# A change to a kernel

A Trainium2 kernel in raw Bass. Each change is traced through the code before it is run; then its result is given, and at the end why.

## The inputs

The reference program's inputs, by name, type and shape:

~~~text
x: float32 [2, 1024, 256]
cond_64: float32 [2, 64]
mask_BxS_bf1: bool [2, 1024]
L0_cond_wt: float32 [8, 256]
L0_cond_wg: float32 [8, 64]
L0_cond_w_gate: float32 [8, 256, 128]
L0_cond_w_up: float32 [8, 256, 128]
L0_cond_w_down: float32 [8, 128, 256]
L0_cond_sw_gate: float32 [256, 256]
L0_cond_sw_up: float32 [256, 256]
L0_cond_sw_down: float32 [256, 256]
L0_attn_Wq: float32 [256, 256]
L0_attn_bq: float32 [256]
L0_attn_Wk: float32 [256, 256]
L0_attn_bk: float32 [256]
L0_attn_Wv: float32 [256, 256]
L0_attn_bv: float32 [256]
L0_attn_Wo: float32 [256, 256]
L0_attn_bo: float32 [256]
L0_attn_rel_emb: float32 [1023, 16]
L0_cond2_g_norm: float32 [256]
L0_cond2_Wq: float32 [256, 1024]
L0_cond2_Wkv: float32 [256, 128]
L0_cond2_q_scale: float32 [64]
L0_cond2_k_scale: float32 [64]
L0_cond2_null_attn_bias: float32 [16]
L0_cond2_w0: float32 [1, 256]
L0_cond2_b0: float32 [256]
L0_cond2_g0: float32 [256]
L0_cond2_w1: float32 [256, 256]
L0_cond2_b1: float32 [256]
L0_cond2_g1: float32 [256]
L0_cond2_w2: float32 [256, 16]
L0_cond2_b2: float32 [16]
L0_cond2_Wout: float32 [1024, 256]
L0_cond2_g_out: float32 [256]
L0_ffn_ln_g: float32 [256]
L0_ffn_ln_b: float32 [256]
L0_ffn_rW: float32 [256, 8]
L0_ffn_rb: float32 [8]
L0_ffn_W1: float32 [8, 256, 512]
L0_ffn_b1: float32 [8, 512]
L0_ffn_W2: float32 [8, 512, 256]
L0_ffn_b2: float32 [8, 256]
~~~

## The kernel

This version passes the check below. Parts that the changes do not touch are left out, as marked.

~~~python
from contextlib import ExitStack
import concourse.bass as bass
from concourse import mybir
F32 = mybir.dt.float32
F16 = mybir.dt.float16
U32 = mybir.dt.uint32
U8 = mybir.dt.uint8
ALU = mybir.AluOpType
ACT = mybir.ActivationFunctionType
X = mybir.AxisListType.X
P = 128
B, S, H = 2, 1024, 256
T = B * S
TT = T // P
KC = H // P
E = 8
M = 128
NS = 2
GE = E + NS
F = 512
FC = F // P
TC = T // 512
HI, LO = 0, 1
PRODUCTS = ((HI, HI), (HI, LO), (LO, HI))
class Scope:
    def __init__(self, nc, stack, prefix=""):
        self.nc, self.stack, self.prefix = nc, stack, prefix
    def sb(self, name, shape, dt):
        return self.stack.enter_context(self.nc.sbuf_tensor(self.prefix + name, shape, dt))
    def banks(self, name, n, dt=F32):
        return self.stack.enter_context(self.nc.psum_tensor(self.prefix + name, [P, n, 2048 // (4 if dt == F32 else 2)], dt))
    def sem(self, name):
        sem = self.nc.alloc_semaphore(self.prefix + name)
        SEMAPHORES.append(sem)
        return sem
# ... lines 36 to 40 left out
class Chain:
    def __init__(self, eng, sem):
        self.eng, self.sem, self.base, self.n = eng, sem, 0, 0
    def __call__(self, ins):
        self.n += 1
        ins.then_inc(self.sem, 1)
        self.eng.wait_ge(self.sem, self.base + self.n)
def part(i):
    return slice(i, i + 1)
def constants(nc, k):
    with ExitStack() as stack:
# ... lines 52 to 54 left out
        with nc.Block() as block:
            @block.gpsimd
            def _(pool):
                pool.memset(k.ident32[:], 0.0).then_inc(blank, 1)
                pool.memset(k.ones[:], 1.0).then_inc(made, 1)
                pool.iota(k.iota[:], [[1, E]], 0, 0, True).then_inc(made, 1)
# ... lines 61 to 64 left out
                pool.tensor_copy(k.ident16[:], k.ident32[:]).then_inc(made, 1)
# ... lines 66 to 70 left out
def transpose_split(nc, k, src, name, tiles=TT):
    with ExitStack() as stack:
        s = Scope(nc, stack)
        ps = s.banks(name + "_ps", 4)
        turned = s.sem(name + "_turned")
        hi_done = s.sem(name + "_hi_done")
        lo_done = s.sem(name + "_lo_done")
        G = tiles // 2
        with nc.Block() as block:
            @block.tensor
            def _(pe):
                for g in range(G):
                    if g >= 4:
                        pe.wait_ge(lo_done, g - 3)
                    for kc in range(KC):
                        for a in range(2):
                            last = nc.tensor.transpose(ps[:, g % 4, (kc * 2 + a) * P:(kc * 2 + a + 1) * P],
                                                       src[:, 2 * g + a, kc * P:(kc + 1) * P], k.ident32[:])
                    last.then_inc(turned, 1)
            @block.scalar
            def _(act):
                for g in range(G):
                    act.wait_ge(turned, g + 1)
                    nc.scalar.copy(k.zT[:, HI, :, g * 2 * P:(g + 1) * 2 * P],
                                   ps[:, g % 4, :].rearrange("p (c t) -> p c t", c=KC)).then_inc(hi_done, 1)
            @block.vector
            def _(dve):
                for g in range(G):
                    dve.wait_ge(hi_done, g + 1)
                    nc.vector.tensor_tensor(k.zT[:, LO, :, g * 2 * P:(g + 1) * 2 * P],
                                            ps[:, g % 4, :].rearrange("p (c t) -> p c t", c=KC),
                                            k.zT[:, HI, :, g * 2 * P:(g + 1) * 2 * P],
# ... lines 103 to 109 stand in the diff
            self.hi_done = s.sem("weights_hi_done")
            self.lo_done = [s.sem(f"weights_lo_done{i}") for i in range(2)]
    def staged(self, n):
        p, *rest = self.jobs[n][1].shape
        size = rest[0] * (rest[1] if len(rest) == 2 else 1)
        flat = self.stage[0:p, n % self.n, 0:size]
        return flat.rearrange("p (a b) -> p a b", a=rest[0]) if len(rest) == 2 else flat
    def load(self, sp):
        for n, (src, _, _) in enumerate(self.jobs):
            if n >= self.n:
                sp.wait_ge(self.lo_done[n % 2], (n - self.n) // 2 + 1)
            sp.dma_start(self.staged(n), src).then_inc(self.loaded[n % self.n], 16)
    def hi(self, act, last=None):
        end = len(self.jobs) if last is None else min(last + 1, len(self.jobs))
        for n in range(self.begun, end):
# ... lines 125 to 130 stand in the diff
            self.nc.gpsimd.tensor_tensor(lo, self.staged(n), hi, ALU.subtract).then_inc(self.lo_done[0], 1)
    def lo_odd(self, dve):
        for n, (_, hi, lo) in list(enumerate(self.jobs))[1::2]:
            dve.wait_ge(self.hi_done, n + 1)
            self.nc.vector.tensor_tensor(lo, self.staged(n), hi, ALU.subtract).then_inc(self.lo_done[1], 1)
def split_weights(nc, jobs, name, width=4096):
    with ExitStack() as stack:
        s = Scope(nc, stack)
        stage = s.sb(name + "_stage", [P, 2, width], F32)
        loaded = [s.sem(f"{name}_loaded{i}") for i in range(2)]
        hi_done = s.sem(name + "_hi_done")
        lo_done = s.sem(name + "_lo_done")
        def staged(n):
# ... lines 144 to 152 left out
        with nc.Block() as block:
            @block.sync
            def _(sp):
                for n, (src, _, _) in enumerate(jobs):
                    if n >= 2:
                        sp.wait_ge(lo_done, n - 1)
                    sp.dma_start(staged(n), src).then_inc(loaded[n % 2], 16)
            @block.scalar
            def _(act):
                for n, (_, hi, _) in enumerate(jobs):
                    act.wait_ge(loaded[n % 2], 16 * (n // 2 + 1))
                    nc.scalar.copy(hi, staged(n)).then_inc(hi_done, 1)
            @block.vector
            def _(dve):
                for n, (_, hi, lo) in enumerate(jobs):
                    dve.wait_ge(loaded[n % 2], 16 * (n // 2 + 1))
                    dve.wait_ge(hi_done, n + 1)
                    nc.vector.tensor_tensor(lo, staged(n), hi, ALU.subtract).then_inc(lo_done, 1)
def routing(nc, k, name, wr, gate, rb, scale, finish, W):
    with ExitStack() as stack:
        s = Scope(nc, stack)
        ps = s.banks(name + "_ps", 2)
        L = s.sb(name + "_L", [P, TT, E], F32)
        pm = s.sb(name + "_pm", [P, TT, E], F32)
        mask2 = s.sb(name + "_mask2", [P, TT, E], F32)
        best = s.sb(name + "_best", [P, TT, 8], F32)
        idx = s.sb(name + "_idx", [P, TT, 8], U32)
        idxf = s.sb(name + "_idxf", [P, TT, 8], F32)
        col = s.sb(name + "_col", [P, 4, TT], F32)
        gsb = s.sb(name + "_g", [B, 64], F32)
        wsb = s.sb(name + "_w", [E, 64], F32)
        gT = s.sb(name + "_gT", [64, B, P], F32)
        wT = s.sb(name + "_wT", [64, E], F32)
        rbr = s.sb(name + "_rb", [1, E], F32)
        ones32 = s.sb(name + "_ones", [1, P], F32)
        loaded = s.sem(name + "_loaded")
        turned = s.sem(name + "_turned")
        ready = s.sem(name + "_rows_ready")
        logits = s.sem(name + "_logits")
        centred = s.sem(name + "_centred")
        exps = s.sem(name + "_exps")
        steps = s.sem(name + "_steps")
        with nc.Block() as block:
            @block.sync
            def _(sp):
                if gate:
                    sp.dma_start(gsb[:], gate[0]).then_inc(loaded, 16)
                    sp.dma_start(wsb[:], gate[1]).then_inc(loaded, 16)
                else:
                    sp.dma_start(rbr[:], rb.rearrange("(a e) -> a e", a=1)).then_inc(loaded, 16)
                    sp.wait_ge(loaded, 16)
            @block.tensor
            def _(pe):
                if gate:
                    pe.wait_ge(loaded, 32)
                    nc.tensor.transpose(ps[0:64, 1, 0:B], gsb[:], k.ident32[0:B, 0:B])
                    nc.tensor.transpose(ps[0:64, 1, 16:16 + E], wsb[:], k.ident32[0:E, 0:E]).then_inc(turned, 1)
# ... lines 210 to 224 left out
                last.then_inc(logits, 1)
            @block.scalar
            def _(act):
                act.wait_ge(centred, 1)
                nc.scalar.activation(L[:], L[:], ACT.Exp).then_inc(exps, 1)
            @block.vector
            def _(dve):
                link = Chain(dve, steps)
                if gate:
                    dve.wait_ge(turned, 1)
                    link(nc.vector.tensor_copy(gT[:], ps[0:64, 1, 0:B].unsqueeze(2).broadcast_to([64, B, P])))
                    nc.vector.tensor_copy(wT[:], ps[0:64, 1, 16:16 + E]).then_inc(ready, 1)
                else:
                    nc.vector.memset(ones32[:], 1.0).then_inc(ready, 1)
                wide = lambda c: col[:, c, :].unsqueeze(2).broadcast_to([P, TT, E])
                dve.wait_ge(logits, 1)
# ... lines 241 to 243 left out
                nc.vector.tensor_tensor(L[:], L[:], wide(0), ALU.subtract).then_inc(centred, 1)
                dve.wait_ge(exps, 1)
# ... lines 246 to 248 left out
                for tt in range(TT):
                    nc.vector.max(best[:, tt, :], L[:, tt, :]).then_inc(steps, 1)
                link.n += TT
                dve.wait_ge(steps, link.n)
                for tt in range(TT):
                    nc.vector.max_index(idx[:, tt, :], best[:, tt, :], L[:, tt, :]).then_inc(steps, 1)
                link.n += TT
                dve.wait_ge(steps, link.n)
                link(nc.vector.tensor_copy(idxf[:], idx[:]))
                lane = k.iota[:].unsqueeze(1).broadcast_to([P, TT, E])
# ... lines 259 to 270 left out
def expert_weight(W, e, t):
    if isinstance(e, int):
        return W[:, e, t:t + 1]
    return W[:].rearrange("p e t -> p (e t)")[:, bass.ds(e * TT + t, 1)]
def load_rows(nc, src, rows, name, jobs=(), arrived=None):
    with ExitStack() as stack:
        s = Scope(nc, stack, name + "_")
        loaded = s.sem("loaded") if arrived is None else arrived
        weights = WeightJobs(nc, s, jobs, 4)
        with nc.Block() as block:
            @block.sync
            def _(sp):
                sp.dma_start(rows[:], src.rearrange("b (t p) h -> p (b t) h", p=P)).then_inc(loaded, 16)
                weights.load(sp)
                if arrived is None:
                    sp.wait_ge(loaded, 16)
            @block.scalar
            def _(act):
                weights.hi(act)
            @block.gpsimd
            def _(pool):
                weights.lo_even(pool)
            @block.vector
            def _(dve):
                weights.lo_odd(dve)
def store_rows(nc, rows, out):
    with ExitStack() as stack:
        stored = Scope(nc, stack).sem("rows_stored")
        with nc.Block() as block:
            @block.sync
# ... lines 301 to 333 stand in the diff
        pg = s.banks("gate_ps", 2)
        pu = s.banks("up_ps", 2)
        py = s.banks("down_ps", 4)
        small = s.sb("gate_small", [P, 2, 512], F32)
        leaky = s.sb("gate_leaky", [P, 2, 512], F32)
        prod = s.sb("gate_prod", [P, 2, 512], F32)
        parts = s.sb("gate_parts", [P, 2, 2, 512], F16)
        hid_ready = s.sem("hid_ready")
        small_ready = s.sem("small_ready")
        leaky_ready = s.sem("leaky_ready")
        prod_ready = s.sem("prod_ready")
        hi_ready = s.sem("prod_hi_ready")
# ... lines 346 to 352 stand in the diff
                pe.sem_inc(down_ready, 8)
                def hidden(e, c):
                    n = TC * e + c
                    pe.wait_ge(prod_ready, n + 1)
                    for bank, w in ((pg, wg), (pu, wu)):
                        i = 0
                        for a, b in PRODUCTS:
                            for kc in range(KC):
                                last = nc.tensor.matmul(bank[:, c % 2, :], block_col(w[:, a, kc], e, M),
                                                        k.zT[:, b, kc, c * 512:(c + 1) * 512],
                                                        start=(i == 0), stop=(i == 5))
                                i += 1
                    last.then_inc(hid_ready, 1)
                def down(e, c):
# ... lines 367 to 369 left out
                    for j in range(4):
                        pe.wait_ge(down_free, 4 * n + j + 1)
                        for i, (a, b) in enumerate(PRODUCTS):
# ... lines 373 to 375 left out
                def block_of(e, following):
                    for c in range(TC):
                        if c + 1 < TC:
                            hidden(e, c + 1)
                        elif following is not None:
# ... lines 381 to 383 left out
                with pe.Fori(0, GE - 1) as e:
                    block_of(e, e + 1)
                block_of(GE - 1, None)
            @block.scalar
            def _(act):
                with act.Fori(0, GE) as e:
                    for c in range(TC):
# ... lines 391 to 395 left out
                        act.wait_ge(down_ready, 4 * n + 4)
                        nc.scalar.copy(parts[:, c % 2, HI, :], prod[:, c % 2, :]).then_inc(hi_ready, 1)
            @block.gpsimd
            def _(pool):
                pool.sem_inc(lo_ready, 2)
                with pool.Fori(0, GE) as e:
                    for c in range(TC):
                        n = TC * e + c
                        pool.wait_ge(hi_ready, n + 1)
                        nc.gpsimd.tensor_tensor(parts[:, c % 2, LO, :], prod[:, c % 2, :],
                                                parts[:, c % 2, HI, :], ALU.subtract).then_inc(lo_ready, 1)
            @block.vector
# ... lines 408 to 415 stand in the diff
                    nc.vector.tensor_tensor(leaky[:, c % 2, :], pg[:, c % 2, :], small[:, c % 2, :],
                                            ALU.max).then_inc(leaky_ready, 1)
                    dve.wait_ge(leaky_ready, n + 1)
                    dve.wait_ge(lo_ready, n + 1)
                    nc.vector.tensor_tensor(prod[:, c % 2, :], pu[:, c % 2, :], leaky[:, c % 2, :],
                                            ALU.mult).then_inc(prod_ready, 1)
                def weigh(e, c):
                    n = TC * e + c
                    for j in range(4):
                        t = 4 * c + j
                        dve.wait_ge(down_ready, 8 + 4 * n + j + 1)
                        nc.vector.scalar_tensor_tensor(out=acc[:, t, :], in0=py[:, j, 0:H],
                                                       scalar=expert_weight(W, e, t), in1=acc[:, t, :],
                                                       op0=ALU.mult, op1=ALU.add).then_inc(down_free, 1)
                def block_of(e, following):
                    for c in range(TC):
                        if c + 1 < TC:
                            product(e, c + 1)
                        elif following is not None:
# ... lines 435 to 437 left out
                with dve.Fori(0, GE - 1) as e:
                    block_of(e, e + 1)
                block_of(GE - 1, None)
NH = 16
D = H // NH
RT = S // P
LB = 32
QT = P // LB
REL = 1023
RK = 2 * 3 * D
# ... lines 448 to 454 left out
def turned_weights(nc, k, jobs, name):
    with ExitStack() as stack:
        s = Scope(nc, stack)
        ps = s.banks(name + "_wturn_ps", len(jobs))
        rows = s.sb(name + "_wturn_rows", [P, len(jobs), KC, H], F32)
        loaded = s.sem(name + "_wturn_loaded")
        turned = s.sem(name + "_wturn_turned")
        hi_done = s.sem(name + "_wturn_hi_done")
        with nc.Block() as block:
            @block.sync
            def _(sp):
                for n, (src, _) in enumerate(jobs):
                    sp.dma_start(rows[:, n], src.rearrange("(c p) d -> p c d", p=P)).then_inc(loaded, 16)
            @block.tensor
            def _(pe):
                pe.wait_ge(loaded, 16 * len(jobs))
                for n in range(len(jobs)):
                    for dc in range(KC):
                        for ec in range(KC):
                            last = nc.tensor.transpose(ps[:, n, dc * H + ec * P:dc * H + (ec + 1) * P],
                                                       rows[:, n, ec, dc * P:(dc + 1) * P], k.ident32[:])
                    last.then_inc(turned, 1)
            @block.scalar
            def _(act):
                for n, (_, w) in enumerate(jobs):
                    act.wait_ge(turned, n + 1)
                    nc.scalar.copy(w[:, HI], ps[:, n, :].rearrange("p (c e) -> p c e", c=KC)).then_inc(hi_done, 1)
            @block.vector
            def _(dve):
                for n, (_, w) in enumerate(jobs):
                    dve.wait_ge(hi_done, n + 1)
                    nc.vector.tensor_tensor(w[:, LO], ps[:, n, :].rearrange("p (c e) -> p c e", c=KC),
                                            w[:, HI], ALU.subtract)
def queries_keys(nc, k, jobs, parts, stored, rel):
    with ExitStack() as stack:
        s = Scope(nc, stack)
        ps = s.banks("proj_ps", 4)
        bias = s.sb("proj_bias", [P, 2, KC], F32)
        full = s.sb("proj_full", [P, 4, 512], F32)
        loaded = s.sem("proj_loaded")
# ... lines 495 to 497 left out
        hi_done = s.sem("proj_hi_done")
        lo_done = s.sem("proj_lo_done")
        steps = [(j, ec, c) for j in range(2) for ec in range(KC) for c in range(TC)]
        with nc.Block() as block:
            @block.sync
            def _(sp):
# ... lines 504 to 507 left out
                for j, (_, _, _, dst) in enumerate(jobs):
                    sp.wait_ge(lo_done, 8 * (j + 1))
                    sp.wait_ge(hi_done, 8 * (j + 1))
# ... lines 511 to 514 left out
            def _(pool):
                rel.gpsimd(pool)
# ... lines 517 to 531 left out
            def _(act):
                act.wait_ge(scaled, 2)
                for n, (j, ec, c) in enumerate(steps):
                    act.wait_ge(ready, n + 1)
                    if n >= 4:
                        act.wait_ge(lo_done, n - 3)
                    nc.scalar.activation(full[:, n % 4, :], ps[:, n % 4, :], ACT.Identity,
                                         bias=bias[:, j, ec:ec + 1], scale=jobs[j][2]).then_inc(full_ready, 1)
            @block.vector
            def _(dve):
                dve.wait_ge(loaded, 32)
                for j in range(2):
                    nc.vector.tensor_scalar(bias[:, j, :], bias[:, j, :], jobs[j][2], None, ALU.mult).then_inc(scaled, 1)
                rel.vector(dve)
                for n, (j, ec, c) in enumerate(steps):
                    dve.wait_ge(full_ready, n + 1)
                    cols = slice(c * 512, (c + 1) * 512)
                    nc.vector.tensor_copy(parts[:, j, HI, ec, cols], full[:, n % 4, :]).then_inc(hi_done, 1)
                    dve.wait_ge(hi_done, n + 1)
                    nc.vector.tensor_tensor(parts[:, j, LO, ec, cols], full[:, n % 4, :],
                                            parts[:, j, HI, ec, cols], ALU.subtract).then_inc(lo_done, 1)
def values(nc, k, wv, bv, V, stored):
    with ExitStack() as stack:
        s = Scope(nc, stack)
        ps = s.banks("v_ps", 4)
        bias = s.sb("v_bias", [P, H], F32)
        full = s.sb("v_full", [P, 4, H], F32)
        loaded = s.sem("v_loaded")
        ready = s.sem("v_ready")
        full_ready = s.sem("v_full_ready")
        hi_done = s.sem("v_hi_done")
        lo_done = s.sem("v_lo_done")
        heads = lambda t: t.rearrange("p (h d) -> p h d", d=D)
        with nc.Block() as block:
            @block.sync
            def _(sp):
                sp.dma_start(bias[:], bv.rearrange("(a d) -> a d", a=1).broadcast_to([P, H])).then_inc(loaded, 16)
                sp.wait_ge(stored, 64)
            @block.gpsimd
            def _(pool):
                pool.memset(V[:, :, :, 2 * D:2 * D + 1], 1.0)
# ... lines 573 to 585 left out
            def _(act):
                for t in range(TT):
                    act.wait_ge(full_ready, t + 1)
                    nc.scalar.copy(V[:, t, :, 0:D], heads(full[:, t % 4, :])).then_inc(hi_done, 1)
# ... lines 590 to 603 left out
class RelativeRows:
    WRAP = 512
    def __init__(self, nc, k, s, rel, RS, half, quarter):
        self.nc, self.k, self.rel, self.RS, self.half, self.quarter = nc, k, rel, RS, half, quarter
        self.ps = s.banks("rel_ps", 2)
        self.rows = s.sb("rel_rows", [P, 8, D], F32)
        self.full = s.sb("rel_full", [D, 2048], F32)
        self.parts = s.sb("rel_parts", [D, 2, 2048], F16)
        self.loaded = s.sem("rel_loaded")
        self.turned = s.sem("rel_turned")
        self.cleared = s.sem("rel_cleared")
        self.steps = s.sem("rel_steps")
        self.placed = s.sem("rel_placed")
        self.masks = s.sem("rel_masks")
    def sync(self, sp):
        rel, rows, parts, RS = self.rel, self.rows, self.parts, self.RS
# ... lines 620 to 634 left out
    def gpsimd(self, pool):
        quarter, half, masks = self.quarter, self.half, self.masks
# ... lines 637 to 639 left out
        for l, group in enumerate(FOUR):
            rows = quarter[:, l:l + 1]
# ... lines 642 to 660 left out
    def vector(self, dve):
        nc, full, parts, WRAP = self.nc, self.full, self.parts, self.WRAP
        link = Chain(dve, self.steps)
        dve.wait_ge(self.turned, 1)
        turned_rows = self.ps[0:D].rearrange("p a b -> p (a b)")
        end = WRAP + REL
# ... lines 667 to 669 left out
        link.n = 3
# ... lines 671 to 676 left out
def relative_attention(nc, k, qd, kd, Q, KT, RS, half, quarter, V, o):
    with ExitStack() as stack:
        s = Scope(nc, stack, "rel_")
        pm = s.banks("max_ps", 2)
# ... lines 681 to 700 left out
        turned = s.sem("top_turned")
# ... lines 702 to 714 left out
        with nc.Block() as block:
# ... lines 716 to 741 left out
            def _(pe):
# ... lines 743 to 767 left out
                def turn(n, u):
                    pe.wait_ge(raw_free, RT * n + RT + 2)
                    pe.wait_ge(row_ready, n + 1)
                    for c in range(QT):
                        last = nc.tensor.transpose(ptop[:, 0, c * P:(c + 1) * P], top[:, u % 2, c * P:(c + 1) * P],
                                                   k.ident16[:])
                    last.then_inc(turned, 1)
# ... lines 775 to 883 left out
            def _(dve):
                dve.sem_inc(raw_free, 2)
                dve.sem_inc(out_done, 1)
                def lay(n, u, i, t):
# ... lines 888 to 901 left out
                    last = nc.vector.tensor_tensor(
# ... lines 903 to 962 left out
def output_rows(nc, k, w, bias, dst, name, tiles=TT, add=True, arrived=None):
    with ExitStack() as stack:
        s = Scope(nc, stack)
        ps = s.banks(name + "_ps", 4)
        row = s.sb(name + "_bias", [P, H], F32)
        loaded = s.sem(name + "_loaded")
# ... lines 969 to 973 left out
            def _(sp):
                sp.dma_start(row[:], bias.rearrange("(a d) -> a d", a=1).broadcast_to([P, H])).then_inc(loaded, 16)
# ... lines 976 to 1001 left out
QH, QD = 16, 64
# ... lines 1003 to 1005 left out
PAD = P
TL = PAD + S
VW = QD + 1
def row_of(v):
    return v.rearrange("(a d) -> a d", a=1)
def layer_norm(nc, src, dst, n, gain, shift, name, silu=False, jobs=(), gain_rows=None):
    with ExitStack() as stack:
        s = Scope(nc, stack, name + "_")
        rows = s.sb("rows", [P, 2, H], F32) if gain_rows is None else gain_rows
# ... lines 1015 to 1019 left out
        loaded = s.sem("loaded")
        steps = s.sem("steps")
# ... lines 1022 to 1029 left out
        weights = WeightJobs(nc, s, jobs, 4)
        G = n // 4
        of = lambda g: slice(4 * g, 4 * g + 4)
        wide = lambda i: rows[:, i, :].unsqueeze(1).broadcast_to([P, 4, H])
        with nc.Block() as block:
            @block.sync
            def _(sp):
                for i, x in enumerate(params):
                    sp.dma_start(rows[:, i, :], row_of(x).broadcast_to([P, H])).then_inc(loaded, 16)
                weights.load(sp)
            @block.gpsimd
            def _(pool):
                weights.lo_even(pool)
# ... lines 1043 to 1088 left out
def position_rows(nc, w0, b0, dst):
    with ExitStack() as stack:
        s = Scope(nc, stack, "pos_")
        rows = s.sb("rows", [P, 2, H], F32)
        pos = s.sb("distance", [P, RT], F32)
        loaded = s.sem("loaded")
# ... lines 1095 to 1097 left out
            def _(sp):
                sp.dma_start(rows[:, 0, :], w0.broadcast_to([P, H])).then_inc(loaded, 16)
                sp.dma_start(rows[:, 1, :], row_of(b0).broadcast_to([P, H])).then_inc(loaded, 16)
            @block.gpsimd
            def _(pool):
                pool.iota(pos[:], [[P, RT]], 0, 1, True).then_inc(counted, 1)
            @block.vector
            def _(dve):
                dve.wait_ge(loaded, 32)
                dve.wait_ge(counted, 1)
                for c in range(RT):
                    nc.vector.scalar_tensor_tensor(out=dst[:, c, :], in0=rows[:, 0, :], scalar=pos[:, c:c + 1],
                                                   in1=rows[:, 1, :], op0=ALU.mult, op1=ALU.add)
def bias_table(nc, k, w2, b2, q_scale, k_scale, null_bias, table, null_d, table_d, copied, early, nb):
    with ExitStack() as stack:
        s = Scope(nc, stack, "table_")
        ps = s.banks("ps", 2)
        col = s.sb("col", [QH, 8], F32)
        scales = s.sb("scales", [QH, 2, QD], F32)
        loaded = s.sem("loaded")
        rooted = s.sem("rooted")
        ready = s.sem("ready")
        steps = s.sem("steps")
# ... lines 1121 to 1137 left out
            def _(pe):
                for c in range(2):
                    i = 0
                    for a, b in PRODUCTS:
                        for kc in range(KC):
                            last = nc.tensor.matmul(ps[0:QH, c, :], w2[:, a, kc, :], k.zT[:, b, kc, c * 512:(c + 1) * 512],
                                                    start=(i == 0), stop=(i == 5))
                            i += 1
                last.then_inc(ready, 1)
# ... lines 1147 to 1165 left out
            def _(act):
                act.wait_ge(steps, 3)
                nc.scalar.activation(col[:, 4:5], col[:, 2:3], ACT.Sqrt, scale=64.0).then_inc(rooted, 1)
                act.wait_ge(steps, 10)
                act.wait_ge(early_loaded, 16 * (len(early) + 1))
                act.dma_start(table_d, table[:]).then_inc(copied, 16)
def causal_operands(nc, k, wq, wkv, srow, nk, nb, m8, q_d, KT, V, V32, side, null, copied):
    with ExitStack() as stack:
# ... lines 1174 to 1210 left out
        steps = s.sem("steps")
        unit_ready = s.sem("unit_ready")
        hi_done = s.sem("hi_done")
        lo_done = s.sem("lo_done")
# ... lines 1215 to 1217 left out
        turned = s.sem("turned")
# ... lines 1219 to 1221 left out
        with nc.Block() as block:
            @block.sync
            def _(sp):
                for t in range(TT):
                    sp.wait_ge(q_moved, 2 * (t + 1))
                    sp.dma_start(q_d[:, :, t * P:(t + 1) * P].rearrange("h p t -> p h t"), QT[:, t % 3]).then_inc(stored[t % 3], 16)
                for i in range(3):
                    sp.wait_ge(stored[i], 16 * len(range(i, TT, 3)))
                sp.wait_ge(copied, 16)
# ... lines 1231 to 1250 left out
            def _(pe):
# ... lines 1252 to 1271 left out
                def turn(t):
# ... lines 1273 to 1438 left out
def causal_attention(nc, k, table_d, q_d, KT, V, V32, side, null, nv, o):
    with ExitStack() as stack:
# ... lines 1441 to 1464 left out
        steps = s.sem("steps")
# ... lines 1466 to 1468 left out
        with nc.Block() as block:
            @block.sync
            def _(sp):
                sp.dma_start(nvrow[:], nv.broadcast_to([P, QD])).then_inc(nv_loaded, 16)
                sp.wait_ge(nv_loaded, 16)
                with sp.Fori(0, HP) as g:
                    for u in range(2):
                        n0 = 4 * g + 2 * u
                        sp.wait_ge(sum_ready, SUMS + NP * (n0 - 2))
                        src = bass.AP(tensor=table_d.tensor, offset=(2 * g + u) * TL + PAD - (P - 1), ap=[[1, P], [1, S]])
# ... lines 1479 to 1567 left out
            def _(dve):
                dve.sem_inc(sum_ready, SUMS)
                dve.sem_inc(pv_free, 2)
                def taken(n, i):
# ... lines 1572 to 1593 left out
                def norm(n, g, v, i):
# ... lines 1595 to 1597 left out
                    acc = pv[:, 2 * n_par(v):2 * n_par(v) + 2, 0:4 * VW].rearrange("p a (t c) -> p a t c", c=VW)
# ... lines 1599 to 1641 left out
def causal_output(nc, k, o, w, dst):
    with ExitStack() as stack:
        s = Scope(nc, stack, "causal_out_")
        pt = s.banks("turn_ps", 4)
        ps = s.banks("ps", 2)
        oT = s.sb("oT", [P, 2, 2, 8, P], F16)
        turned = s.sem("turned")
        hi_done = s.sem("hi_done")
        lo_done = s.sem("lo_done")
        ready = s.sem("ready")
        copied = s.sem("copied")
        with nc.Block() as block:
            @block.tensor
            def _(pe):
                def turn(t):
                    for c in range(2):
                        n = 2 * t + c
                        if n >= 4:
                            pe.wait_ge(lo_done, n - 3)
                        for i in range(4):
                            x = (4 * c + i) * P
                            last = nc.tensor.transpose(pt[:, n % 4, i * P:(i + 1) * P], o[:, t, x:x + P], k.ident32[:])
                        last.then_inc(turned, 1)
# ... lines 1665 to 1679 left out
            def _(act):
                for n in range(2 * TT):
                    t, c = n // 2, n % 2
                    act.wait_ge(turned, n + 1)
                    if t >= 2:
                        act.wait_ge(ready, t - 1)
                    nc.scalar.copy(oT[:, t % 2, HI, 4 * c:4 * c + 4, :],
                                   pt[:, n % 4, :].rearrange("p (c t) -> p c t", t=P)).then_inc(hi_done, 1)
# ... lines 1688 to 1702 left out
    jobs = []
    for kc in range(KC):
# ... lines 1705 to 1713 left out
def gelu_operands(nc, k, b1, b2, W, b1T, x):
    with ExitStack() as stack:
# ... lines 1716 to 1718 left out
        rows = s.sb("b1_rows", [E * FC, P], F32)
# ... lines 1720 to 1722 left out
        loaded = s.sem("loaded")
# ... lines 1724 to 1732 left out
        with nc.Block() as block:
            @block.sync
            def _(sp):
                sp.dma_start(rows[:], b1.rearrange("e (c p) -> (e c) p", p=P)).then_inc(loaded, 16)
                sp.dma_start(b2r[:], b2).then_inc(loaded, 16)
# ... lines 1738 to 1756 left out
            def _(act):
                act.wait_ge(loaded, 32)
                nc.scalar.copy(b2s[:, HI, :], b2r[:]).then_inc(b2_hi, 1)
                act.wait_ge(w_turned, 1)
                nc.scalar.copy(WT[:, HI, :], pt[0:E].rearrange("p a b -> p (a b)")).then_inc(w_hi, 1)
            @block.vector
            def _(dve):
# ... lines 1764 to 1770 left out
                for n in range(TT // 2):
                    dve.wait_ge(ready, n + 1)
                    pair = x[:, 2 * n:2 * n + 2, :]
                    nc.vector.tensor_tensor(pair, pb[:, n % 4, :].rearrange("p (t h) -> p t h", h=H), pair,
                                            ALU.add).then_inc(added, 1)
def gelu_experts(nc, k, w1, w2, b1T, W, acc):
    with ExitStack() as stack:
        s = Scope(nc, stack, "gelu_")
        ph = s.banks("hid_ps", FC)
        py = s.banks("down_ps", 4)
# ... lines 1781 to 1790 left out
        with nc.Block() as block:
# ... lines 1792 to 1845 left out
            def _(pool):
                pool.sem_inc(lo_ready, 8)
                with pool.Fori(0, E) as e:
                    for c in range(TC):
                        for f in range(FC):
                            m = FC * (TC * e + c) + f
                            pool.wait_ge(hi_ready, m + 1)
                            nc.gpsimd.tensor_tensor(parts[:, c % 2, LO, f, :], full[:, c % 2, f, :],
                                                    parts[:, c % 2, HI, f, :], ALU.subtract).then_inc(lo_ready, 1)
            @block.vector
            def _(dve):
# ... lines 1857 to 1866 left out
                def weigh(e, c):
                    n = TC * e + c
                    for j in range(4):
                        t = 4 * c + j
                        dve.wait_ge(down_ready, 8 + 4 * n + j + 1)
                        nc.vector.scalar_tensor_tensor(out=acc[:, t, :], in0=py[:, j, 0:H],
                                                       scalar=expert_weight(W, e, t), in1=acc[:, t, :],
                                                       op0=ALU.mult, op1=ALU.add).then_inc(down_free, 1)
# ... lines 1875 to 1895 left out
        def _(dve):
            for t in range(TT):
                nc.vector.tensor_tensor(dst[:, t, :], dst[:, t, :], src[:, t, :], ALU.add)
def build(nc, a, out):
    with ExitStack() as stack:
        s = Scope(nc, stack)
        SEMAPHORES.clear()
        class Kept:
            ident32 = s.sb("ident32", [P, P], F32)
# ... lines 1905 to 1907 left out
            iota = s.sb("iota", [P, E], F32)
            acc = s.sb("acc_rows", [P, TT, H], F32)
        k = Kept
        constants(nc, k)
        with ExitStack() as inner:
            g = Scope(nc, inner)
            k.zT = g.sb("xT", [P, 2, KC, T], F16)
            wg = g.sb("wg", [P, 2, KC, GE, M], F16)
            wu = g.sb("wu", [P, 2, KC, GE, M], F16)
            wd = g.sb("wd", [P, 2, GE, H], F16)
            wr = g.sb("wr", [P, 2, KC, E], F16)
            W = g.sb("W", [P, GE, TT], F32)
            jobs = []
            for w, name, shared in ((wg, "L0_cond_w_gate", "L0_cond_sw_gate"), (wu, "L0_cond_w_up", "L0_cond_sw_up")):
                for kc in range(KC):
                    jobs.append((a[name][:, kc * P:(kc + 1) * P, :].rearrange("e p m -> p e m"),
                                 w[:, HI, kc, 0:E, :], w[:, LO, kc, 0:E, :]))
                    jobs.append((a[shared][kc * P:(kc + 1) * P, :].rearrange("p (e m) -> p e m", e=NS),
                                 w[:, HI, kc, E:GE, :], w[:, LO, kc, E:GE, :]))
            jobs.append((a["L0_cond_w_down"].rearrange("e m h -> m e h"), wd[:, HI, 0:E, :], wd[:, LO, 0:E, :]))
# ... lines 1928 to 1937 stand in the diff
            g = Scope(nc, inner)
            qd = nc.dram_tensor("query_parts", (2, H, T), F16, kind="Internal").ap()
            kd = nc.dram_tensor("key_parts", (2, H, T), F16, kind="Internal").ap()
            V = g.sb("V", [P, TT, NH, 2 * D + 1], F16)
            RS = g.sb("RS", [RK, 2, RW], F16)
            quarter = g.sb("quarter", [RK, 4], F16)
            half = g.sb("half", [RK, 2], F16)
            with ExitStack() as first:
                f = Scope(nc, first)
                k.zT = f.sb("yT", [P, 2, KC, T], F16)
                transpose_split(nc, k, k.acc, "y")
                wq, wk, wv = (f.sb(n, [P, 2, KC, H], F16) for n in ("wq", "wk", "wv"))
                turned_weights(nc, k, [(a["L0_attn_Wq"], wq), (a["L0_attn_Wk"], wk), (a["L0_attn_Wv"], wv)], "qkv")
                parts = f.sb("proj_parts", [P, 2, 2, KC, T], F16)
                stored = f.sem("proj_stored")
                with ExitStack() as rows:
                    rel = RelativeRows(nc, k, Scope(nc, rows), a["L0_attn_rel_emb"], RS, half, quarter)
# ... lines 1955 to 1957 left out
            with ExitStack() as main:
                f = Scope(nc, main)
                Q = f.sb("Q", [RK, NH, QB * P], F16)
                KT = f.sb("KT", [RK, B, NH // 2, S], F16)
                relative_attention(nc, k, qd, kd, Q, KT, RS, half, quarter, V, k.acc[:].rearrange("p t h -> p (t h)"))
# ... lines 1963 to 1973 left out
        with ExitStack() as inner:
            g = Scope(nc, inner)
            q_d = nc.dram_tensor("unit_queries", (QH, P, T), F16, kind="Internal").ap()
            table_d = nc.dram_tensor("bias_tables", (QH, TL), F32, kind="Internal").ap()
# ... lines 1978 to 2026 left out
        with ExitStack() as inner:
# ... lines 2028 to 2030 left out
            wr = g.sb("f_wr", [P, 2, KC, E], F16)
            b1T = g.sb("f_b1T", [P, E * FC], F32)
            W = g.sb("f_W", [P, E, TT], F32)
# ... lines 2034 to 2070 left out
~~~

## The check

Each version is built for the chip and then run in the instruction-level simulator with its race detector on. The run must end, and the outputs must be finite and agree with the reference within bounds. A version can fail by a data race, a semaphore race, a deadlock, NaN or inf, wrong values, a read of memory that it has not written, or a refusal by the build. The simulator fills memory that was never written with NaN and refuses most reads of bytes that still belong to an earlier tile.

## Change 1, to the kernel above

~~~diff
--- before.py
+++ after.py
@@ -103,7 +103,7 @@
                                             ALU.subtract).then_inc(lo_done, 1)
 class WeightJobs:
     def __init__(self, nc, s, jobs, buffers=2):
-        self.nc, self.jobs, self.begun, self.n = nc, jobs, 0, buffers
+        self.nc, self.jobs, self.begun, self.taken, self.n = nc, jobs, 0, 0, buffers
         if jobs:
             self.stage = s.sb("weight_stage", [P, buffers, 2048], F32)
             self.loaded = [s.sem(f"weights_loaded{i}") for i in range(buffers)]
@@ -125,6 +125,13 @@
             act.wait_ge(self.loaded[n % self.n], 16 * (n // self.n + 1))
             self.nc.scalar.copy(self.jobs[n][1], self.staged(n)).then_inc(self.hi_done, 1)
         self.begun = max(self.begun, end)
+    def lo(self, dve, last=None):
+        end = len(self.jobs) if last is None else min(last + 1, len(self.jobs))
+        for n in range(self.taken, end):
+            _, hi, lo = self.jobs[n]
+            dve.wait_ge(self.hi_done, n + 1)
+            self.nc.vector.tensor_tensor(lo, self.staged(n), hi, ALU.subtract).then_inc(self.lo_done[n % 2], 1)
+        self.taken = max(self.taken, end)
     def lo_even(self, pool):
         for n, (_, hi, lo) in list(enumerate(self.jobs))[0::2]:
             pool.wait_ge(self.hi_done, n + 1)
@@ -301,33 +308,161 @@
             def _(sp):
                 sp.dma_start(out.rearrange("b (t p) h -> p (b t) h", p=P), rows[:]).then_inc(stored, 16)
                 sp.wait_ge(stored, 16)
-def gated_router_weights(nc, k, wt, wr, W):
+def arrive_and_route(nc, k, src, x, jobs, wt, gate, wr, W, acc):
     with ExitStack() as stack:
-        s = Scope(nc, stack)
-        ps = s.banks("wt_ps", 1)
-        rows = s.sb("wt_rows", [E, H], F32)
-        loaded = s.sem("wt_loaded")
-        turned = s.sem("wt_turned")
-        hi_done = s.sem("wt_hi_done")
+        s = Scope(nc, stack, "in_")
+        ps = s.banks("turn_ps", 4)
+        pr = s.banks("router_ps", 2)
+        weights = WeightJobs(nc, s, jobs, 4)
+        wrows = s.sb("router_rows", [E, H], F32)
+        gsb = s.sb("gate_rows", [B, 64], F32)
+        wsb = s.sb("gate_weights", [E, 64], F32)
+        gT = s.sb("gate_T", [64, B, P], F32)
+        wT = s.sb("gate_weights_T", [64, E], F32)
+        half = s.sb("gate_logits", [P, B, E], F32)
+        L = s.sb("L", [P, TT, E], F32)
+        pm = s.sb("pm", [P, TT, E], F32)
+        mask2 = s.sb("mask2", [P, TT, E], F32)
+        best = s.sb("best", [P, TT, 8], F32)
+        idx = s.sb("idx", [P, TT, 8], U32)
+        idxf = s.sb("idxf", [P, TT, 8], F32)
+        col = s.sb("col", [P, 4, TT], F32)
+        x_loaded = [s.sem(f"x_loaded{c}") for c in range(4)]
+        small_loaded = s.sem("small_loaded")
+        small_turned = s.sem("small_turned")
+        gate_ready = s.sem("gate_rows_ready")
+        gate_made = s.sem("gate_logits_made")
+        turned = s.sem("x_turned")
+        hi_done = s.sem("x_hi_done")
+        lo_done = s.sem("x_lo_done")
+        router_hi = s.sem("router_hi_done")
+        router_ready = s.sem("router_ready")
+        logits = s.sem("logits")
+        centred = s.sem("centred")
+        exps = s.sem("exps")
+        steps = s.sem("steps")
+        G = TT // 2
         with nc.Block() as block:
             @block.sync
             def _(sp):
-                sp.dma_start(rows[:], wt).then_inc(loaded, 16)
+                for c in range(4):
+                    sp.dma_start(x[:, 4 * c:4 * c + 4, :], src.rearrange("b (t p) h -> p (b t) h", p=P)[:, 4 * c:4 * c + 4, :])\
+                        .then_inc(x_loaded[c], 16)
+                weights.load(sp)
             @block.tensor
             def _(pe):
-                pe.wait_ge(loaded, 16)
+                def turn(g):
+                    if g % 2 == 0:
+                        pe.wait_ge(x_loaded[g // 2], 16)
+                    if g >= 4:
+                        pe.wait_ge(lo_done, g - 3)
+                    for kc in range(KC):
+                        for a in range(2):
+                            last = nc.tensor.transpose(ps[:, g % 4, (kc * 2 + a) * P:(kc * 2 + a + 1) * P],
+                                                       x[:, 2 * g + a, kc * P:(kc + 1) * P], k.ident32[:])
+                    last.then_inc(turned, 1)
+                pe.wait_ge(small_loaded, 48)
                 for kc in range(KC):
-                    last = nc.tensor.transpose(ps[:, 0, kc * E:(kc + 1) * E], rows[:, kc * P:(kc + 1) * P],
-                                               k.ident32[0:E, 0:E])
-                last.then_inc(turned, 1)
+                    nc.tensor.transpose(pr[:, 1, kc * E:(kc + 1) * E], wrows[:, kc * P:(kc + 1) * P], k.ident32[0:E, 0:E])
+                nc.tensor.transpose(pr[0:64, 1, 32:32 + B], gsb[:], k.ident32[0:B, 0:B])
+                nc.tensor.transpose(pr[0:64, 1, 48:48 + E], wsb[:], k.ident32[0:E, 0:E]).then_inc(small_turned, 1)
+                turn(0)
+                turn(1)
+                pe.wait_ge(gate_ready, 2)
+                pe.wait_ge(router_ready, 1)
+                for b in range(B):
+                    last = nc.tensor.matmul(pr[:, 1, 64 + b * E:64 + (b + 1) * E], gT[:, b, :], wT[:], start=True, stop=True)
+                last.then_inc(gate_made, 1)
+                for g in range(2, G):
+                    turn(g)
+                for tt in range(TT):
+                    pe.wait_ge(lo_done, tt // 2 + 1)
+                    i = 0
+                    for a, b in PRODUCTS:
+                        for kc in range(KC):
+                            last = nc.tensor.matmul(pr[:, 0, tt * E:(tt + 1) * E], k.zT[:, a, kc, tt * P:(tt + 1) * P],
+                                                    wr[:, b, kc, :], start=(i == 0), stop=(i == 5))
+                            i += 1
+                last.then_inc(logits, 1)
+            @block.scalar
+            def _(act):
+                act.dma_start(wrows[:], wt).then_inc(small_loaded, 16)
+                act.dma_start(gsb[:], gate[0]).then_inc(small_loaded, 16)
+                act.dma_start(wsb[:], gate[1]).then_inc(small_loaded, 16)
+                for g in range(G):
+                    act.wait_ge(turned, g + 1)
+                    nc.scalar.copy(k.zT[:, HI, :, g * 2 * P:(g + 1) * 2 * P],
+                                   ps[:, g % 4, :].rearrange("p (c t) -> p c t", c=KC)).then_inc(hi_done, 1)
+                weights.hi(act, 3)
+                act.wait_ge(centred, 1)
+                nc.scalar.activation(L[:], L[:], ACT.Exp).then_inc(exps, 1)
+                weights.hi(act)
+            @block.gpsimd
+            def _(pool):
+                pool.memset(acc[:], 0.0)
+                pool.memset(W[:, E:GE, :], 1.0)
             @block.vector
             def _(dve):
-                nc.vector.memset(W[:, E:GE, :], 1.0)
-                turned_w = ps[:, 0, 0:KC * E].rearrange("p (c e) -> p c e", c=KC)
-                dve.wait_ge(turned, 1)
-                nc.vector.tensor_copy(wr[:, HI, :, :], turned_w).then_inc(hi_done, 1)
-                dve.wait_ge(hi_done, 1)
-                nc.vector.tensor_tensor(wr[:, LO, :, :], turned_w, wr[:, HI, :, :], ALU.subtract)
+                turned_w = pr[:, 1, 0:KC * E].rearrange("p (c e) -> p c e", c=KC)
+                dve.wait_ge(small_turned, 1)
+                nc.vector.tensor_copy(wr[:, HI, :, :], turned_w).then_inc(router_hi, 1)
+                nc.vector.tensor_copy(gT[:], pr[0:64, 1, 32:32 + B].unsqueeze(2).broadcast_to([64, B, P])).then_inc(gate_ready, 1)
+                nc.vector.tensor_copy(wT[:], pr[0:64, 1, 48:48 + E]).then_inc(gate_ready, 1)
+                dve.wait_ge(router_hi, 1)
+                nc.vector.tensor_tensor(wr[:, LO, :, :], turned_w, wr[:, HI, :, :], ALU.subtract).then_inc(router_ready, 1)
+                link = Chain(dve, steps)
+                def lo_part(g):
+                    dve.wait_ge(hi_done, g + 1)
+                    nc.vector.tensor_tensor(k.zT[:, LO, :, g * 2 * P:(g + 1) * 2 * P],
+                                            ps[:, g % 4, :].rearrange("p (c t) -> p c t", c=KC),
+                                            k.zT[:, HI, :, g * 2 * P:(g + 1) * 2 * P],
+                                            ALU.subtract).then_inc(lo_done, 1)
+                for g in range(3):
+                    lo_part(g)
+                dve.wait_ge(gate_made, 1)
+                link(nc.vector.tensor_scalar(half[:], pr[:, 1, 64:64 + B * E].rearrange("p (b e) -> p b e", b=B),
+                                             0.5, None, ALU.mult))
+                for g in range(3, G):
+                    lo_part(g)
+                weights.lo(dve, 1)
+                wide = lambda c: col[:, c, :].unsqueeze(2).broadcast_to([P, TT, E])
+                dve.wait_ge(logits, 1)
+                for b in range(B):
+                    rows = slice(b * RT, (b + 1) * RT)
+                    nc.vector.scalar_tensor_tensor(
+                        out=L[:, rows, :], in0=pr[:, 0, 0:TT * E].rearrange("p (t e) -> p t e", e=E)[:, rows, :], scalar=0.5,
+                        in1=half[:, b, :].unsqueeze(1).broadcast_to([P, RT, E]), op0=ALU.mult, op1=ALU.add)\
+                        .then_inc(steps, 1)
+                link.n += B
+                dve.wait_ge(steps, link.n)
+                link(nc.vector.tensor_reduce(col[:, 0, :], L[:], X, ALU.max))
+                nc.vector.tensor_tensor(L[:], L[:], wide(0), ALU.subtract).then_inc(centred, 1)
+                weights.lo(dve, 3)
+                dve.wait_ge(exps, 1)
+                link(nc.vector.tensor_reduce(col[:, 1, :], L[:], X, ALU.add))
+                link(nc.vector.reciprocal(col[:, 2, :], col[:, 1, :]))
+                link(nc.vector.tensor_tensor(L[:], L[:], wide(2), ALU.mult))
+                for tt in range(TT):
+                    nc.vector.max(best[:, tt, :], L[:, tt, :]).then_inc(steps, 1)
+                link.n += TT
+                weights.lo(dve, 5)
+                dve.wait_ge(steps, link.n)
+                for tt in range(TT):
+                    nc.vector.max_index(idx[:, tt, :], best[:, tt, :], L[:, tt, :]).then_inc(steps, 1)
+                link.n += TT
+                weights.lo(dve, 7)
+                dve.wait_ge(steps, link.n)
+                link(nc.vector.tensor_copy(idxf[:], idx[:]))
+                lane = k.iota[:].unsqueeze(1).broadcast_to([P, TT, E])
+                link(nc.vector.tensor_tensor(pm[:], lane, idxf[:, :, 0:1].broadcast_to([P, TT, E]), ALU.is_equal))
+                link(nc.vector.tensor_tensor(mask2[:], lane, idxf[:, :, 1:2].broadcast_to([P, TT, E]), ALU.is_equal))
+                link(nc.vector.tensor_tensor(pm[:], pm[:], mask2[:], ALU.add))
+                link(nc.vector.tensor_tensor(pm[:], pm[:], L[:], ALU.mult))
+                link(nc.vector.tensor_reduce(col[:, 3, :], pm[:], X, ALU.add))
+                link(nc.vector.tensor_scalar(col[:, 3, :], col[:, 3, :], 1e-20, None, ALU.add))
+                link(nc.vector.reciprocal(col[:, 2, :], col[:, 3, :]))
+                link(nc.vector.tensor_tensor(W[:, 0:E, :].rearrange("p e t -> p t e"), pm[:], wide(2), ALU.mult))
+                weights.lo(dve)
 def gated_experts(nc, k, wg, wu, wd, W, acc):
     with ExitStack() as stack:
         s = Scope(nc, stack)
@@ -346,7 +481,6 @@
         lo_ready = s.sem("prod_lo_ready")
         down_ready = s.sem("down_ready")
         down_free = s.sem("down_banks_free")
-        cleared = s.sem("acc_cleared")
         with nc.Block() as block:
             @block.tensor
             def _(pe):
@@ -408,8 +542,6 @@
             def _(dve):
                 dve.sem_inc(prod_ready, 2)
                 dve.sem_inc(down_free, 4)
-                nc.vector.memset(acc[:], 0.0).then_inc(cleared, 1)
-                dve.wait_ge(cleared, 1)
                 def product(e, c):
                     n = TC * e + c
                     dve.wait_ge(small_ready, n + 1)
@@ -1928,10 +2060,7 @@
             jobs.append((a["L0_cond_sw_down"].rearrange("(e m) h -> m e h", e=NS), wd[:, HI, E:GE, :], wd[:, LO, E:GE, :]))
             with ExitStack() as first:
                 x = Scope(nc, first).sb("x_rows", [P, TT, H], F32)
-                load_rows(nc, a["x"], x, "x", jobs)
-                transpose_split(nc, k, x, "x")
-            gated_router_weights(nc, k, a["L0_cond_wt"], wr, W)
-            routing(nc, k, "gated_router", wr, (a["cond_64"], a["L0_cond_wg"]), None, 0.5, (1e-20, ALU.add), W)
+                arrive_and_route(nc, k, a["x"], x, jobs, a["L0_cond_wt"], (a["cond_64"], a["L0_cond_wg"]), wr, W, k.acc)
             gated_experts(nc, k, wg, wu, wd, W, k.acc)
         end_of_part(nc)
         with ExitStack() as inner:
~~~

### Trace

1. Hunks in order.
- `WeightJobs.__init__`: adds the counter `taken`.
- New method `lo`: DVE subtracts, waiting on `hi_done` and incrementing `lo_done[n % 2]`.
- `gated_router_weights` gives way to `arrive_and_route`: 4 banks `turn_ps`, 2 banks `router_ps`, small SBUF tiles, 17 named semaphores plus those of `WeightJobs`. SP, PE, ACT, Pool and DVE all take part.
- `gated_experts`: loses `cleared`, the DVE memset of `acc` and its wait.
- `build`: four calls become one, with `x` still allocated.

2. Space. PSUM takes 4 + 2 = 6 of 8 banks. In SBUF the stage is 4 × 2048 × 4 = 32 KiB and `x` is 16 KiB, as `load_rows` already had together. The added small tiles come to roughly 6 KiB. `acc`, `zT`, `wg`, `wu` and `wd` total about 62 KiB. This is far below the limit of about 208 KiB.

3. Weight staging. The visible list makes four jobs each for `wg` and `wu`, and two for `wd`: 10 jobs. The largest is 8 × 256 = 2048 elements, exactly the stage width. `load` issues jobs 0 to 3 freely. Job 4 waits for `lo_done[0]` ≥ 1 (job 0), job 5 for `lo_done[1]` ≥ 1 (job 1), job 8 for `lo_done[0]` ≥ 3 (job 4) and job 9 for `lo_done[1]` ≥ 3 (job 5). `lo` increments `self.lo_done[n % 2]`, so the parity matches. It first waits for `hi_done` ≥ n + 1, so the ACT read of the slot is also ordered before the reload. Each slot has its own `loaded` semaphore, and its second load is issued only after its first was consumed, which heeds the DMA warning about sharing a semaphore in flight.

4. Can the split order between ACT and DVE deadlock? ACT does eight x copies, `weights.hi(act, 3)`, the Exp, then `weights.hi(act)`. DVE `weights.lo(dve, 1)` needs jobs 0 and 1, which ACT copies before waiting on `centred`. `weights.lo(dve, 3)` also needs only copies made before that wait. `centred` is incremented before this second call, so ACT can proceed. After `exps`, `weights.lo(dve, 5)` needs jobs 4 and 5; their loads need jobs 0 and 1 subtracted, which is done. Jobs 6 and 7 need 2 and 3; jobs 8 and 9 need 4 and 5. Every dependency precedes its wait in program order, so no cycle exists.

5. The x path. SP sends four chunks, each with its own semaphore. `turn(0)` waits for `x_loaded[0]` and reads rows 0 and 1; `turn(1)` reads rows 2 and 3, in the same chunk. `turn(6)` waits for `x_loaded[3]` and reads rows 12 and 13, and `turn(7)` reads rows 14 and 15. At g = 4 bank 0 is reused after `lo_done` ≥ 1; g = 7 reuses bank 3 after `lo_done` ≥ 4. DVE increments after `hi_done` g + 1, so ACT and DVE have both left the bank. ACT waits for `turned` before reading, and DVE waits for ACT, so no two engines share a bank at once.

6. Does the gate section close a loop with `for g in range(3)` on DVE? PE issues the small transposes and turns 0 and 1, then waits for `gate_ready` 2 and `router_ready` 1. DVE produces both before its first `lo_part`; its only earlier waits are `small_turned` and its own `router_hi`. PE then issues the gate matmuls and continues to `turn(2)`, so `hi_done` reaches 3 and DVE finishes `lo_part(2)`. `gate_made` is already independent of it. `turn(4)` to `turn(7)` need `lo_done` 1 to 4: the first three precede the gate wait, and the fourth comes from `lo_part(3)` after it. The path advances to `lo_done` = 8.

7. Bank 1 of `router_ps`. Columns 0:16, 32:34 and 48:56 hold transposes, and 64:80 hold gate logits. The last transpose raises `small_turned`; the Trainium skill's TensorE page says matmuls complete in program order, so all are landed. DVE's reads end at `gate_ready` 2 and `router_ready` 1. Only then does PE write 64:80 in the same bank. `start=True` there clears written bits, not data, and both matmuls are one-step groups. DVE reads 64:80 after `gate_made`; PE never returns to bank 1.

8. Bank 0 of `router_ps`. PE writes 16 groups of six matmuls. Group tt waits for `lo_done` tt // 2 + 1: tt = 0 needs 1, tt = 9 needs 5, tt = 15 needs 8. Those increments follow both halves of `zT`. Groups run one after another, so a later start flag cannot spoil an open sum; the skill's PSUM page says only bits are cleared. DVE reads bank 0 after `logits`, while earlier DVE reads of bank 1 are in a different bank. `wr` is complete at `router_ready`, which PE waited for.

9. Operand legality. The gate matmul has K = 64, stationary [64, 128], moving [64, 8], output [128, 8]. The `scalar_tensor_tensor` has one PSUM tensor, `pr`, and one SBUF tensor, `half`; the PSUM page permits a single PSUM tensor input on VectorE. Its slices rows 0:8 and 8:16 match `B` = 2 and `RT` = 8. Pool touches only SBUF `acc` and `W`. Names `RT`, `half`, `best` and `k.iota` are all defined before execution.

10. DVE read-after-write. The skill's VectorE page warns that the DRAIN after every DVE op does not make a same-engine read-after-write safe. Here `half` is linked at `steps` = 1. The two L writes raise it to 3 before the reduce, which links 4. The subtract is ordered to ACT by `centred`, and DVE waits `exps` before reading L again. Sum, reciprocal and multiply link 5, 6 and 7. Sixteen maxima reach 23 and sixteen indices reach 39, with waits for both. Interposed weight subtractions use other buffers and semaphores. The remaining masks, sums and reciprocal are linked individually before W is written.

11. Arithmetic. The new logit is 0.5 × x-logit + 0.5 × gate-logit. The old call passed scale 0.5 and the same gate inputs, and the final 1e-20 addition is retained. Token tile b × 8 + t uses `half[:, b, :]`, agreeing with x order `(b t)`. Columns E:GE of W get 1.0 and 0:E are written by DVE, disjoint.

12. The moved clear. Does the removed `cleared` wait leave `acc` unordered against its first accumulation? Pool now clears `acc` inside the preceding Block, and `gated_experts` opens a later Block. The same boundary carries final writes without a semaphore in `turned_weights`, whose `w[:, LO]` has no increment. It also carries the old W memset, so a block's compute writes complete before its successors. Nothing in the new block writes `acc` otherwise, and x is a separate tile.

13. Semaphore counts. `small_loaded` is waited only at its full 48 from three 16s. `gate_ready` is waited at its full 2. `lo_done` and weight counters each have one incrementing engine. No ambiguous wait appears.

14. No fault is found. The riskiest new access is the gate matmul into bank 1 after DVE reads, closed by `pe.wait_ge(gate_ready, 2)` and `pe.wait_ge(router_ready, 1)`. The moved clear rests on the Block boundary. The forecast is that the check passes.

Verdict before the run: it passes the check (chance of passing: 88 in 100).

### Result

The version passed the check. It also gave the right result on a Trainium2 chip.

## Why change 1 passed

A near version failed with a data race:

~~~text
PsumBankConflict: PSUM bank conflict (core 0): PE WRITE(in_router_ps) and the earlier DVE READ(in_router_ps) both use PSUM bank 5, partitions 0-31, and nothing orders them: the earlier instruction is DVE instruction #4 and engine PE is only synchronized with DVE instructions through #3.
Prior Instruction I-319 : DVE TensorTensor wait:S[in_router_hi_done]>=1 out=[dt.float16@wr_set+16:[[32, 128], [1, 16]]] in=[dt.float32@in_router_ps_set+512:[[1024, 128], [1, 16]], dt.float16@wr_set:[[32, 128], [1, 16]]] op=AluOpType.subtract  update:S[in_router_ready]++1
[cut]
~~~

From that version to this one:

~~~diff
--- before.py
+++ after.py
@@ -370,4 +370,5 @@
                 turn(1)
                 pe.wait_ge(gate_ready, 2)
+                pe.wait_ge(router_ready, 1)
                 for b in range(B):
                     last = nc.tensor.matmul(pr[:, 1, 64 + b * E:64 + (b + 1) * E], gT[:, b, :], wT[:], start=True, stop=True)
@@ -375,5 +376,4 @@
                 for g in range(2, G):
                     turn(g)
-                pe.wait_ge(router_ready, 1)
                 for tt in range(TT):
                     pe.wait_ge(lo_done, tt // 2 + 1)
~~~

The tightest place is bank 1 of `router_ps`. It holds the turned router weights in columns 0:16, the turned gate rows in 32:34 and gate weights in 48:56, and then takes the gate logits in 64:80. DVE's last read of the first contents is the subtract `nc.vector.tensor_tensor(wr[:, LO, :, :], turned_w, wr[:, HI, :, :], ALU.subtract)`, which increments `router_ready`. It comes after the two copies that raise `gate_ready` to 2, so `pe.wait_ge(gate_ready, 2)` alone does not cover it. `pe.wait_ge(router_ready, 1)` before the gate matmuls does.

The near version had that wait only after the turns. Its message names the pair: a PE write of `in_router_ps` against DVE instruction #4, the subtract, with PE synchronized only through #3, the `wT` copy. The columns are disjoint, but the rule goes by bank and quadrant: the Trainium skill's PSUM page says two engines on one bank × quadrant collide whatever the address, and the message says the same.

Moving the wait closes no cycle of waits: DVE reaches the subtract needing only `small_turned` and `router_hi`. The later matmuls that read `wr` still follow it in PE's order.

The trace in hindsight. The forecast was right. Step 7 decided it: DVE's reads of bank 1 end at `gate_ready` 2 and `router_ready` 1, and "Only then does PE write 64:80 in the same bank". Step 6 shows that the two waits close no loop.

Step 13 is only loose in "each have one incrementing engine", if its weight counters include the `loaded` semaphores, which DMAs raise; its counts hold, three 16s against 48 among them. Step 12 rests on what a Block's end does, which is not printed; the pass supports it in the simulator, and the chip run gave the right result. Step 11 compares with routing lines partly left out; the pass settles the values.

To carry over. When a PSUM bank is reused at other columns, check that the writer waits for the last read by each other engine of anything in that bank and quadrant, not just for the reads that feed the new write.
